# A change to a kernel

A Trainium2 kernel in raw Bass. Each change is traced through the code before it is run; then its result is given, and at the end why.

## The inputs

From the reference program:

~~~python
kernel_name = 'mk_xattn_ffn_d1_seqx_r4_57a114'
~~~

The reference program's inputs, by name, type and shape:

~~~text
x: float32 [2, 1024, 256]
ctx_1024: float32 [2, 77, 256]
mask_BxS2_if1: int32 [2, 77]
L0_xattn_W: float32 [256, 256]
L0_xattn_diagonal: float32 [256]
L0_ffn_in_proj_w: float32 [768, 256]
L0_ffn_in_proj_b: float32 [768]
L0_ffn_out_proj_w: float32 [256, 256]
L0_ffn_out_proj_b: float32 [256]
L0_ffn_ln1_g: float32 [256]
L0_ffn_ln1_b: float32 [256]
L0_ffn_ln2_g: float32 [256]
L0_ffn_ln2_b: float32 [256]
L0_ffn_wg: float32 [256, 8]
L0_ffn_w1: float32 [8, 256, 1024]
L0_ffn_b1: float32 [8, 1024]
L0_ffn_w2: float32 [8, 1024, 256]
L0_ffn_b2: float32 [8, 256]
~~~

## The kernel

This version passes the check below. Parts that the changes do not touch are left out, as marked.

~~~python
from contextlib import ExitStack
import concourse.bass as bass
from concourse import mybir
ALU = mybir.AluOpType
ACT = mybir.ActivationFunctionType
AX = mybir.AxisListType
F32 = mybir.dt.float32
BF16 = mybir.dt.bfloat16
I32 = mybir.dt.int32
P = 128
EPS = 1e-5
NEG = -10000.0
K, V, Q = 0, 1, 2
def block_kernel(nc, x, ctx_in, mask, w_x, diag, w_in, b_in, w_out, b_out, g1, be1, g2, be2,
                 wg, w1, b1, w2, b2, out, xdisp):
    L, N, D = x.shape
    S2 = ctx_in.shape[1]
    E, _, FF = w1.shape
    NJ = N // P
    T = L * NJ
    DC = D // P
    FT = FF // P
    H = 4
    HD = D // H
    CAP = L * N // E
    PW = L * D
    DW = 2 * D + 2
    GATE, TOK = 2 * D, 2 * D + 1
    NTOK = 2 * L * N
    TA0 = NJ - 2
    assert L == 2 and NJ == E and DC == 2 and FT == 8 and NJ % 2 == 0 and CAP == 2 * P
    with ExitStack() as ctx:
        def sb(name, shape, dt=F32):
            return ctx.enter_context(nc.sbuf_tensor(name, shape, dt))
        def sem(name):
            return ctx.enter_context(nc.semaphore(name))
        def bank(name):
            return ctx.enter_context(nc.psum_tensor(name, [P, 512], F32))
# ... lines 39 to 111 left out
        WW = 2 * DC * FF
# ... lines 113 to 123 left out
        before = sb("before", [P, P], BF16)
# ... lines 125 to 128 left out
        xeT = w1T[:, :, :].rearrange("p (b c) n -> p b c n", b=4)
        base = x_sb
        disp_f = disp[:, :, :].rearrange("p t w -> p (t w)")
        zo, zt = disp_f[:, 0:NJ * PW], disp_f[:, NJ * PW:2 * NJ * PW]
        TA, TB, WA, WB, AC, BQ, BV, BK = [bank(n) for n in
                                          ("tpA", "tpB", "w1tA", "w1tB", "w12acc", "psQ", "psVQ", "psKV")]
        xeT_banks, ye_banks, b12_banks = (TA, TB, AC), (BV, BK, BQ), (WA, WB)
        s_xl0, s_xl1, s_xlr = sem("x0_loaded"), sem("x1_loaded"), sem("xrest_loaded")
        s_wx, s_ctx, s_win, s_wo = sem("wx_loaded"), sem("ctx_loaded"), sem("win_loaded"), sem("wo_loaded")
        s_small, s_rows, s_b2 = sem("small_loaded"), sem("rows_loaded"), sem("b2_loaded")
        s_w1 = [sem("w1_loaded0"), sem("w1_loaded1")]
        s_w2 = [sem("w2_loaded0"), sem("w2_loaded1")]
        s_const, s_ident0, s_ident, s_tri, s_zero = sem("const_ready"), sem("ident_zeroed"), sem("ident_ready"), sem("tri_ready"), sem("zero_ready")
        s_wxT, s_woT, s_winT, s_ctxT, s_b1T = [sem(n) for n in ("wxT_psum", "woT_psum", "winT_psum", "ctxT_psum", "b1T_psum")]
        s_setT = sem("setup_transposes_copied")
        s_x2, s_x2n, s_dn, s_nm = sem("x2rep_psum"), sem("x2n_ready"), sem("b1T_ready"), sem("nmask_step")
        s_xn, s_xnTp, s_xnT = sem("xn_ready"), sem("xnT_psum"), sem("xnT_copied")
        s_x1p, s_x1 = sem("x1rep_psum"), sem("x1rep_ready")
        s_scp, s_shift, s_probs = sem("scores_psum"), sem("shifted_ready"), sem("probs_ready")
        s_prTp, s_prT, s_attp, s_xres = sem("probsT_psum"), sem("probsT_copied"), sem("attended_psum"), sem("xres_ready")
        s_h, s_hTp, s_hT, s_hd = sem("h_ready"), sem("hT_psum"), sem("hT_copied"), sem("hdiffT_ready")
        s_qp, s_kp, s_kvd, s_qv = sem("q_v_psum"), sem("k_v_diff_psum"), sem("k_v_diff_copied"), sem("q_v_biased")
        s_pd, s_pe2, s_o = sem("score_diff_ready"), sem("pair_exp_ready"), sem("o_ready")
        s_oTp, s_oT, s_prp = sem("oT_psum"), sem("oT_copied"), sem("projected_psum")
        s_r, s_y1 = sem("r_ready"), sem("y1_ready")
        s_y1Tp, s_y1T, s_lgp, s_lg = sem("y1T_psum"), sem("y1T_copied"), sem("logits_psum"), sem("logits_copied")
        s_wTp, s_wT = sem("w1T_psum"), sem("w1T_copied")
        s_w12p, s_w12, s_bp, s_b12 = sem("w12_psum"), sem("w12_copied"), sem("b12_step"), sem("b12_accumulated")
        s_hb, s_xb, s_y1c = sem("hb_ready"), sem("xb_ready"), sem("y1_kept")
        s_ln = {n: sem(f"ln_{n}_step") for n in "xhybz"}
        s_var = {n: sem(f"var_{n}_ready") for n in "xhybz"}
        s_ve = {n: sem(f"vareps_{n}_ready") for n in "xhybz"}
        s_rs = {n: sem(f"rstd_{n}_ready") for n in "xhybz"}
        s_att = sem("attention_step")
        s_g, s_gsh, s_gex, s_hot, s_pos = sem("router_step"), sem("gate_shifted"), sem("gate_exp"), sem("onehot_ready"), sem("positions_psum")
        s_slot = sem("slots_ready")
        s_zn, s_zw, s_based, s_bst = [sem(n) for n in ("zn_ready", "zw_ready", "base_ready", "base_stored")]
        s_b12p = sem("b12_psum")
        s_b12r = sem("b12_ready")
        s_zd, s_scat, s_xe = sem("dispatch_zeroed"), sem("scattered"), [sem(f"xe_loaded{e}") for e in range(E)]
        s_xeTp, s_xeT, s_yep, s_ye = sem("xeT_psum"), sem("xeT_copied"), sem("ye_psum"), sem("ye_ready")
        s_z, s_nmr, s_zh, s_zg, s_zo, s_out = sem("z_step"), sem("nmr_ready"), sem("z_normed"), sem("zg_ready"), sem("out_rows_ready"), sem("out_stored")
        x_t = x.rearrange("l (j p) d -> p l j d", p=P)
        x_v = x_sb[:, :].rearrange("p (j l d) -> p l j d", l=L, d=D)
        xe_rows = xdisp.rearrange("(e s p) d -> p e s d", s=2, p=P)
        out_rows = out.rearrange("l n d -> (l n) d")
        block = ctx.enter_context(nc.Block())
        def pair(t, j):
            return t[:, bass.ds(j * PW, PW)].rearrange("p (l d) -> p l d", l=L)
        def both(t):
            return t.rearrange("p (l d) -> p l d", l=L)
        @block.sync
        def _(sp):
            for l in range(L):
                sp.dma_start(x_v[:, l, 0:1, :], x_t[:, l, 0:1, :]).then_inc(s_xl0, 16)
            sp.dma_start(w_raw[:, :, :], w_x.rearrange("(c p) d -> p c d", p=P)).then_inc(s_wx, 16)
            sp.dma_start(ctx_sb[:, :, :], ctx_in.rearrange("l s d -> s l d")).then_inc(s_ctx, 16)
            for l in range(L):
                sp.dma_start(x_v[:, l, 1:2, :], x_t[:, l, 1:2, :]).then_inc(s_xl1, 16)
            sp.dma_start(win_raw[:, :, :], w_in.rearrange("(c p) d -> p c d", p=P)).then_inc(s_win, 16)
            sp.dma_start(wo_raw[:, :, :], w_out.rearrange("(c p) d -> p c d", p=P)).then_inc(s_wo, 16)
            sp.dma_start(w1_sb[:, 0, :, :], w1[0].rearrange("(c p) f -> p c f", p=P)).then_inc(s_w1[0], 16)
            sp.dma_start(w2_sb[:, 0, :, :], w2[0].rearrange("(t p) d -> p t d", p=P)).then_inc(s_w2[0], 16)
            for n, v in (("bq", b_in[0:D]), ("bv", b_in[2 * D:3 * D]), ("bo", b_out), ("g1", g1), ("be1", be1), ("g2", g2), ("be2", be2)):
                sp.dma_start(rows[n][:, :], v.partition_broadcast(P)).then_inc(s_rows, 16)
            for l in range(L):
                sp.dma_start(x_v[:, l, 2:NJ, :], x_t[:, l, 2:NJ, :]).then_inc(s_xlr, 16)
            sp.dma_start(w1_sb[:, 1, :, :], w1[1].rearrange("(c p) f -> p c f", p=P)).then_inc(s_w1[1], 16)
            sp.dma_start(w2_sb[:, 1, :, :], w2[1].rearrange("(t p) d -> p t d", p=P)).then_inc(s_w2[1], 16)
            sp.wait_ge(s_zero, 1)
            for q in range(4):
                sp.dma_start(xdisp[q * CAP * 2:(q + 1) * CAP * 2].rearrange("(p r) d -> p (r d)", p=P), zero[:, :]).then_inc(s_zd, 16)
            sp.wait_ge(s_zd, 16 * 4)
            sp.dma_start(b12, b2.rearrange("(a e) d -> a (e d)", a=1)).then_inc(s_b2, 16)
            out_t = out.rearrange("l (j p) d -> p l j d", p=P)
            with sp.Fori(1, NJ // 2) as i:
                for par in range(2):
                    e = i * 2 + par
                    sp.wait_ge(s_w12p, e - 1)
                    sp.dma_start(w1_sb[:, par, :, :], w1[bass.ds(e, 1)].rearrange("e (c p) f -> p (e c) f", p=P)).then_inc(s_w1[par], 16)
                    sp.wait_ge(s_b12, e - 1)
                    sp.dma_start(w2_sb[:, par, :, :], w2[bass.ds(e, 1)].rearrange("e (t p) d -> p (e t) d", p=P)).then_inc(s_w2[par], 16)
                    sp.wait_ge(s_based, e - 1)
                    sp.dma_start(out_t[:, :, bass.ds(e - 2, 1), :].rearrange("p l j d -> p (l j) d"), pair(base, e - 2)).then_inc(s_bst, 16)
            for j in range(NJ - 2, NJ):
                sp.wait_ge(s_based, j + 1)
                sp.dma_start(out_t[:, :, j], pair(base, j)).then_inc(s_bst, 16)
            sp.wait_ge(s_scat, 16 * T)
            sp.wait_ge(s_w12p, E)
            sp.wait_ge(s_b12, E)
            for e in range(E):
                sp.dma_start(slots[:, e, :, :], xe_rows[:, e]).then_inc(s_xe[e], 16)
            sp.wait_ge(s_out, 16 * 2 * E)
        @block.gpsimd
        def _(pool):
            pool.memset(ident[:, :], 0.0).then_inc(s_ident0, 1)
            pool.wait_ge(s_ident0, 1)
            pool.affine_select(out=ident[:, :], in_=ident[:, :], compare_op=ALU.not_equal, fill=1.0, base=0,
                               pattern=[[-1, P]], channel_multiplier=1).then_inc(s_ident, 1)
            pool.memset(epst[:, :], EPS).then_inc(s_const, 1)
            pool.memset(mhalf[:, :], -0.5).then_inc(s_const, 1)
            pool.wait_ge(s_const, 2)
            def rstd(n, j):
                pool.wait_ge(s_var[n], j + 1)
                if n == "z" and j:
                    pool.wait_ge(s_rs[n], j)
                var, dst = (mvz[:, j, :, 1], rsz[:, j, :]) if n == "z" else (mv[n][:, :, 1], rs[n][:, :])
                pool.tensor_tensor(ve[n][:, :], var, epst[:, :], ALU.add).then_inc(s_ve[n], 1)
                pool.wait_ge(s_ve[n], j + 1)
                pool.tensor_tensor(dst, ve[n][:, :], mhalf[:, :], ALU.pow).then_inc(s_rs[n], 1)
            def constants():
                pool.memset(ones[:, :], 1.0).then_inc(s_const, 1)
                pool.memset(onesb[:, :], 1.0).then_inc(s_zw, 1)
                pool.memset(before[:, :], 1.0).then_inc(s_tri, 1)
                pool.wait_ge(s_tri, 1)
                pool.affine_select(out=before[:, :], in_=before[:, :], compare_op=ALU.is_gt, fill=0.0, base=0,
                                   pattern=[[1, P]], channel_multiplier=-1).then_inc(s_const, 1)
                for e in range(E):
                    pool.memset(rev[:, e:e + 1], float(E - e)).then_inc(s_const, 1)
                for t in range(T):
                    pool.memset(tokrow[:, t:t + 1], float(t * P - NTOK)).then_inc(s_const, 1)
            def scatter(t):
                pool.indirect_dma_start(out=xdisp, out_offset=bass.IndirectOffsetOnAxis(ap=slot[:, t:t + 1], axis=0),
                                        in_=disp[:, t, :], in_offset=None,
                                        bounds_check=E * CAP - 1, oob_is_err=False).then_inc(s_scat, 16)
            def without_expert(j):
                pool.wait_ge(s_zn, j - 1)
                pool.tensor_tensor(both(zw[:, :]), both(zn[:, :]), rows["g2"][:, :].unsqueeze(1).broadcast_to([P, L, D]), ALU.mult).then_inc(s_zw, 1)
                pool.wait_ge(s_zw, j)
                pool.tensor_tensor(pair(base, j - 2), both(zw[:, :]),
                                   disp_lj[:, bass.ds(j - 2, 1), :, D:2 * D].rearrange("p j l d -> p (j l) d"), ALU.add).then_inc(s_based, 1)
            def step(j, par, cross, proj, ahead):
                if ahead:
                    rstd("x", j + 1)
                if proj:
                    rstd("y", j - 2)
                    rstd("b", j - 2)
                if cross:
                    rstd("h", j)
                    pool.wait_ge(s_xres, j * L + L)
                    pool.tensor_tensor(disp_lj[:, bass.ds(j, 1), :, D:2 * D].rearrange("p j l d -> p (j l) d"), both(xres[:, :]),
                                       rows["be2"][:, :].unsqueeze(1).broadcast_to([P, L, D]), ALU.add).then_inc(s_xb, 1)
                    pool.wait_ge(s_h, j + 1)
                    pool.tensor_tensor(both(hb[:, par, :]), both(h_sb[:, par % 2, :]), rows["bo"][:, :].unsqueeze(1).broadcast_to([P, L, D]), ALU.add).then_inc(s_hb, 1)
                if proj:
                    without_expert(j)
            rstd("x", 0)
            constants()
            pool.wait_ge(s_rows, 16 * 7)
            step(0, 0, True, False, True)
            pool.wait_ge(s_setT, 3)
            pool.wait_ge(s_wT, 1)
            pool.wait_ge(s_lg, 1)
            pool.wait_ge(s_y1T, 1)
            pool.memset(zero, 0.0).then_inc(s_zero, 1)
            step(1, 1, True, False, True)
            with pool.Fori(1, NJ // 2 - 1) as i:
                for par in range(2):
                    step(i * 2 + par, par, True, True, True)
            step(NJ - 2, 0, True, True, True)
            step(NJ - 1, 1, True, True, False)
            pool.wait_ge(s_zd, 16 * 4)
            pool.wait_ge(s_y1c, NJ - 2)
            pool.wait_ge(s_slot, 1)
# ... lines 293 to 307 left out
            for e in range(E):
# ... lines 309 to 311 left out
                if e == 0:
                    pool.wait_ge(s_bst, 16 * NJ)
                for s in range(2):
                    c = (e * 2 + s) * D
                    pool.indirect_dma_start(out=out_rows, out_offset=bass.IndirectOffsetOnAxis(ap=toki[:, e, s:s + 1], axis=0),
                                            in_=zo[:, c:c + D], in_offset=None,
                                            bounds_check=L * N - 1, oob_is_err=False).then_inc(s_out, 16)
        @block.scalar
        def _(act):
# ... lines 321 to 324 left out
            def copy(dst, src, done):
                act.activation(dst, src, ACT.Copy).then_inc(done, 1)
# ... lines 327 to 334 left out
            for n, b in enumerate((BQ, BV, BK)):
                copy(winT[:, :, n * D:(n + 1) * D], b[:, :].rearrange("p (c o) -> p c o", c=DC), (s_wT, s_setT, s_lg)[n])
            act.wait_ge(s_woT, 1)
            copy(woT[:, :, :].rearrange("p c o -> p (c o)"), TA[:, :], s_y1T)
            def w1T_copy(j, k):
                act.wait_ge(s_wTp, j * 4 + (k + 1))
                b = (WA, WB)[k % 2]
                copy(w1T[:, 2 * k:2 * k + 2, :].rearrange("p t d -> p (t d)"), b[:, :], s_wT)
            def w12_copy(e):
                act.wait_ge(s_w12p, e + 1)
                copy(w12[:, bass.ds(e * (DC * D), DC * D)], AC[:, :], s_w12)
            def gates(n, a, b):
                act.wait_ge(s_gsh, n)
                act.activation(gex[:, a:b, :], gsh[:, a:b, :], ACT.Exp).then_inc(s_gex, 1)
            def hT_copy(j):
                act.wait_ge(s_hTp, j)
                copy(hT[:, :, :].rearrange("p c n -> p (c n)"), TA[:, :], s_hT)
            def oT_copy(j, b=TA):
                act.wait_ge(s_oTp, j - 1)
                copy(oT[:, :, :].rearrange("p c n -> p (c n)"), b[:, :], s_oT)
            def kvd_copy(j):
                act.wait_ge(s_kp, j)
                copy(kvd[:, :], BK[:, :], s_kvd)
            def pair_exp(j):
                act.wait_ge(s_pd, j)
                act.activation(pe2[:, :, :], dm[:, :, :], ACT.Exp, scale=HD ** -0.5).then_inc(s_pe2, 1)
            def y1_copies(j, par):
                act.wait_ge(s_y1Tp, j - 1)
                copy(y1T[:, :, :].rearrange("p c n -> p (c n)"), TA[:, :], s_y1T)
                copy(disp_lj[:, bass.ds(j - 2, 1), :, 0:D].rearrange("p j l d -> p (j l) d"), both(y1[:, par, :]), s_y1c)
            def xnT_copy(j):
                act.wait_ge(s_xnTp, j + 1)
                copy(xnT[:, :, :].rearrange("p c n -> p (c n)"), TB[:, :], s_xnT)
            def x1T_relu(j):
                act.wait_ge(s_x1p, j + 1)
                act.activation(x1T[:, :, :].rearrange("p c n -> p (c n)"), TB[:, :], ACT.Relu).then_inc(s_x1, 1)
            def scores_exp(j):
                act.wait_ge(s_shift, j + 1)
                for l in range(L):
                    last = act.activation(probs[:, l, :], shifted[:, l, :], ACT.Exp, scale=-1.0,
                                          bias=nmax[:, l:l + 1], accum_out=esum[:, l:l + 1])
                last.then_inc(s_probs, 1)
            def probsT_copy(j):
                act.wait_ge(s_prTp, j + 1)
                copy(probsT[:, :], TB[0:S2, 256:512], s_prT)
# ... lines 380 to 394 left out
            with act.Fori(1, NJ // 2) as i:
                for par in range(2):
                    j = i * 2 + par
                    w1T_copy(j - 1, 0)
                    pair_exp(j - 1)
                    w1T_copy(j - 1, 1)
                    hT_copy(j)
                    xnT_copy(j)
                    oT_copy(j)
                    x1T_relu(j)
                    kvd_copy(j)
                    w1T_copy(j - 1, 2)
                    w1T_copy(j - 1, 3)
                    scores_exp(j)
                    probsT_copy(j)
                    y1_copies(j, par)
                    w12_copy(j - 1)
            w1T_copy(E - 1, 0)
            pair_exp(NJ - 1)
            w1T_copy(E - 1, 1)
            hT_copy(NJ)
            gates(1, 0, TA0)
            kvd_copy(NJ)
            oT_copy(NJ)
            w1T_copy(E - 1, 2)
            pair_exp(NJ)
            w1T_copy(E - 1, 3)
            oT_copy(NJ + 1, BQ)
            y1_copies(NJ, 0)
            w12_copy(E - 1)
            y1_copies(NJ + 1, 1)
            gates(2, TA0, T)
            def z_norm(e):
                act.wait_ge(s_nmr, e + 1)
                for s in range(2):
                    c = (e * 2 + s) * D
                    last = act.activation(zo[:, c:c + D], zt[:, c:c + D], ACT.Identity, scale=rsz[:, e, s:s + 1], bias=nmr[:, e, s:s + 1])
                last.then_inc(s_zh, 1)
            for e in range(E + 2):
                if e < E:
                    act.wait_ge(s_xeTp, e + 1)
                    copy(xeT[:, e % 4, :, :].rearrange("p c n -> p (c n)"), xeT_banks[e % 3][:, :], s_xeT)
                if e >= 2:
                    z_norm(e - 2)
        @block.vector
        def _(dve):
            def norm_stats(n, src, j, steps, at, rstd=True):
                for l in range(L):
                    dve.bn_stats(st[n][:, l, :], src[:, l, :]).then_inc(s_ln[n], 1)
                dve.wait_ge(s_ln[n], j * steps + (at + L))
                dve.tensor_copy(counts[:, :], st[n][:, :, 0])
                for l in range(L):
                    last = dve.bn_aggr(mv[n][:, l, :], st[n][:, l, :])
                last.then_inc(s_var[n], 1)
                if rstd:
                    dve.wait_ge(s_rs[n], j + 1)
            def normed(n, dst, src, l):
                return dve.tensor_scalar(dst, src, mv[n][:, l, 0:1], rs[n][:, l:l + 1], ALU.subtract, ALU.mult)
            def cross_in(j):
                norm_stats("x", pair(x_sb, j), j, 2, 0)
                for l in range(L):
                    last = normed("x", xn[:, l * D:(l + 1) * D], x_sb[:, bass.ds(j * PW + l * D, D)], l)
                last.then_inc(s_xn, 1)
            def scores_shift(j):
                dve.wait_ge(s_nm, 1)
                dve.wait_ge(s_scp, j + 1)
                for l in range(L):
                    last = dve.tensor_tensor_reduce(out=shifted[:, l, :], in0=TB[:, l * S2:(l + 1) * S2], in1=nmask[:, l, :],
                                                    scale=1.0, scalar=3.0e38, op0=ALU.add, op1=ALU.min, accum_out=nmax[:, l:l + 1])
                last.then_inc(s_shift, 1)
            def cross_a(j):
                dve.wait_ge(s_probs, j + 1)
                dve.reciprocal(rsum[:, :], esum[:, :]).then_inc(s_ln["h"], 1)
                dve.wait_ge(s_attp, j + 1)
                if not isinstance(j, int) or j > 0:
                    dve.wait_ge(s_xb, j)
                dve.wait_ge(s_ln["h"], j * 3 + 1)
                for l in range(L):
                    dve.scalar_tensor_tensor(xres[:, l * D:(l + 1) * D], TB[:, l * D:(l + 1) * D], rsum[:, l:l + 1],
                                             x_sb[:, bass.ds(j * PW + l * D, D)], ALU.mult, ALU.add).then_inc(s_xres, 1)
                dve.wait_ge(s_xres, j * L + L)
                norm_stats("h", both(xres[:, :]), j, 3, 1, False)
            def cross_b(j, par):
                dve.wait_ge(s_rs["h"], j + 1)
                if not isinstance(j, int) or j > 1:
                    dve.wait_ge(s_hb, j - 1)
                for l in range(L):
                    last = normed("h", h_sb[:, par, l * D:(l + 1) * D], xres[:, l * D:(l + 1) * D], l)
                last.then_inc(s_h, 1)
            def diff(j):
                dve.wait_ge(s_hT, j)
                dve.tensor_tensor(hdT[:, :, :], hT[:, :, 0:P], hT[:, :, P:2 * P], ALU.subtract).then_inc(s_hd, 1)
            NATT = 10
            def attention_bias(j):
                dve.wait_ge(s_qp, j)
                dve.tensor_tensor(qb[:, 0:D], BQ[:, 0:D], rows["bq"][:, :], ALU.add).then_inc(s_att, 1)
                dve.tensor_tensor(qb[:, D:2 * D], BV[:, D:2 * D], rows["bq"][:, :], ALU.add).then_inc(s_att, 1)
                dve.tensor_tensor(v1b[:, :], BV[:, 0:D], rows["bv"][:, :], ALU.add).then_inc(s_qv, 1)
            def attention_a(j):
                base = (j - 1) * NATT
                dve.wait_ge(s_kvd, j)
                dve.wait_ge(s_att, base + 2)
                dve.tensor_tensor(both(prod[:, :]), both(qb[:, :]), kvd[:, 0:D].unsqueeze(1).broadcast_to([P, L, D]), ALU.mult).then_inc(s_att, 1)
                dve.wait_ge(s_att, base + 3)
                dve.tensor_reduce(dsc[:, :], prod[:, :].rearrange("p (g d) -> p g d", d=HD), AX.X, ALU.add).then_inc(s_att, 1)
                dve.wait_ge(s_att, base + 4)
                dve.tensor_scalar(dm[:, 0, :], dsc[:, :], 0.0, None, ALU.min).then_inc(s_att, 1)
                dve.tensor_scalar(dm[:, 1, :], dsc[:, :], -1.0, 0.0, ALU.mult, ALU.min).then_inc(s_pd, 1)
            def attention_b(j):
                base = (j - 1) * NATT
                dve.wait_ge(s_pe2, j)
                dve.tensor_tensor(psum2[:, :], pe2[:, 0, :], pe2[:, 1, :], ALU.add).then_inc(s_att, 1)
                dve.wait_ge(s_att, base + 6)
                dve.reciprocal(prec[:, :], psum2[:, :]).then_inc(s_att, 1)
                dve.wait_ge(s_att, base + 7)
                dve.tensor_tensor(pr[:, :], pe2[:, 0, :], prec[:, :], ALU.mult).then_inc(s_att, 1)
                dve.wait_ge(s_att, base + 8)
                for l in range(L):
                    dve.tensor_tensor(prod[:, l * D:(l + 1) * D].rearrange("p (h d) -> p h d", d=HD),
                                             kvd[:, D:2 * D].rearrange("p (h d) -> p h d", d=HD),
                                             pr[:, l * H:(l + 1) * H].unsqueeze(2).broadcast_to([P, H, HD]), ALU.mult).then_inc(s_att, 1)
                dve.wait_ge(s_att, base + 10)
                if not isinstance(j, int) or j > 1:
                    dve.wait_ge(s_oTp, j - 1)
                for l in range(L):
                    dve.tensor_tensor(o_sb[:, l * D:(l + 1) * D], prod[:, l * D:(l + 1) * D], v1b[:, :], ALU.add).then_inc(s_o, 1)
            def project_a(j, par, b=TA):
                dve.wait_ge(s_prp, j - 1)
                dve.wait_ge(s_hb, j - 1)
                dve.tensor_tensor(r_sb[:, :], b[:, :], hb[:, par, :], ALU.add).then_inc(s_r, 1)
                dve.wait_ge(s_r, j - 1)
                norm_stats("y", both(r_sb[:, :]), j - 2, 4, 0, False)
            def project_b(j, par):
                dve.wait_ge(s_var["y"], j - 1)
# ... lines 529 to 537 left out
                dve.wait_ge(s_y1, j - 1)
                norm_stats("b", both(y1[:, par, :]), j - 2, 2, 0, False)
            def base_norm(j, par):
                dve.wait_ge(s_rs["b"], j - 1)
                if not isinstance(j, int) or j > 2:
                    dve.wait_ge(s_zw, j - 1)
                for l in range(L):
                    last = normed("b", zn[:, l * D:(l + 1) * D], y1[:, par, l * D:(l + 1) * D], l)
                last.then_inc(s_zn, 1)
            def logits_copy(j):
                dve.wait_ge(s_lgp, j - 1)
                dve.tensor_copy(logits[:, :, bass.ds(j - 2, 1), :].rearrange("p l j e -> p (l j) e"),
                                BK[:, 0:L * E].rearrange("p (l e) -> p l e", l=L)).then_inc(s_lg, 1)
            def bias_sum(e, loaded, par):
# ... lines 552 to 562 left out
                dve.tensor_tensor(odd, odd, b12t[:, :], ALU.add).then_inc(s_b12, 1)
            def step(j, loaded, par, last=False):
                diff(j)
                if not last:
# ... lines 567 to 613 left out
            def then(ins):
                n[0] += 1
                ins.then_inc(s_g, 1)
                dve.wait_ge(s_g, n[0])
            def choose(k, a, b):
                lg = logits[:, :, :, :].rearrange("p l j e -> p (l j) e")[:, a:b, :]
                wide = lambda t: t.unsqueeze(2).broadcast_to([P, b - a, E])
                revb = rev[:, :].unsqueeze(1).broadcast_to([P, b - a, E])
                dve.wait_ge(s_lg, (NJ - 1, NJ + 1)[k - 1])
                then(dve.tensor_reduce(gmax[:, a:b], lg, AX.X, ALU.max))
                then(dve.tensor_tensor(ismax[:, a:b, :], lg, wide(gmax[:, a:b]), ALU.is_ge))
                dve.tensor_tensor(gsh[:, a:b, :], lg, wide(gmax[:, a:b]), ALU.subtract).then_inc(s_gsh, 1)
                then(dve.tensor_tensor(rank[:, a:b, :], ismax[:, a:b, :], revb, ALU.mult))
                then(dve.tensor_reduce(first[:, a:b], rank[:, a:b, :], AX.X, ALU.max))
                dve.tensor_tensor(hot[:, a:b, :], revb, wide(first[:, a:b]), ALU.is_equal).then_inc(s_hot, 1)
            def route(k, a, b):
# ... lines 630 to 637 left out
                then(dve.tensor_reduce(loc[:, a:b], posh[:, a:b, :], AX.X, ALU.add))
                dve.tensor_scalar(over[:, a:b], loc[:, a:b], float(CAP), float(2 * E * CAP), ALU.is_ge, ALU.mult).then_inc(s_g, 1)
                n[0] += 1
                then(dve.scalar_tensor_tensor(slotf[:, a:b], first[:, a:b], -float(CAP), loc[:, a:b], ALU.mult, ALU.add))
                dve.scalar_tensor_tensor(slot[:, a:b], slotf[:, a:b], float(E * CAP), over[:, a:b], ALU.add, ALU.add).then_inc(s_slot, 1)
            diff(NJ)
            dve.wait_ge(s_const, 2 + 2 + E + T)
# ... lines 645 to 651 left out
            project_a(NJ + 1, 1, BQ)
            base_norm(NJ, 0)
            logits_copy(NJ)
            project_b(NJ + 1, 1)
            logits_copy(NJ + 1)
            choose(2, TA0, T)
            route(2, TA0, T)
            base_norm(NJ + 1, 1)
            bias_sum(E - 1, NJ // 2 * 16, 1)
            dve.wait_ge(s_b2, 16)
            for k in range(4):
                dve.wait_ge(s_b12p, k + 1)
                dve.tensor_tensor(b12[:, k * 512:(k + 1) * 512], b12_banks[k % 2][0:1, :], b12[:, k * 512:(k + 1) * 512], ALU.add).then_inc(s_b12r, 1)
            def expert_sum(e):
                dve.wait_ge(s_yep, e + 1)
                dve.tensor_scalar(toki[:, e, :], slots[:, e, :, TOK], float(NTOK), None, ALU.add).then_inc(s_z, 1)
                for s in range(2):
                    c = (e * 2 + s) * D
                    dve.scalar_tensor_tensor(zt[:, c:c + D], ye_banks[e % 3][:, s * D:(s + 1) * D], slots[:, e, s, GATE:GATE + 1],
                                             slots[:, e, s, 0:D], ALU.mult, ALU.add).then_inc(s_z, 1)
                dve.wait_ge(s_z, e * 3 + 3)
                for s in range(2):
                    c = (e * 2 + s) * D
                    dve.bn_stats(st["z"][:, s, :], zt[:, c:c + D]).then_inc(s_ln["z"], 1)
                dve.wait_ge(s_ln["z"], e * 2 + 2)
                for s in range(2):
                    last = dve.bn_aggr(mvz[:, e, s, :], st["z"][:, s, :])
                last.then_inc(s_var["z"], 1)
            def minus_mean_rstd(e):
                dve.wait_ge(s_var["z"], e + 1)
                dve.wait_ge(s_rs["z"], e + 1)
                dve.scalar_tensor_tensor(nmr[:, e, :], mvz[:, e, :, 0], -1.0, rsz[:, e, :], ALU.mult, ALU.mult).then_inc(s_nmr, 1)
            def expert_out(e):
                zs = both(zo[:, e * 2 * D:(e + 1) * 2 * D])
                dve.wait_ge(s_zh, e + 1)
                dve.tensor_tensor(zs, zs, rows["g2"][:, :].unsqueeze(1).broadcast_to([P, 2, D]), ALU.mult).then_inc(s_zg, 1)
                dve.wait_ge(s_zg, e + 1)
                dve.tensor_tensor(zs, zs, slots[:, e, :, D:2 * D], ALU.add).then_inc(s_zo, 1)
            for e in range(E + 2):
                if e < E:
                    expert_sum(e)
                if e >= 2:
                    expert_out(e - 2)
                if 1 <= e <= E:
                    minus_mean_rstd(e - 1)
        @block.tensor
        def _(pe):
            pe.wait_ge(s_ident, 1)
            pe.wait_ge(s_wx, 16)
            for c in range(DC):
                for h in range(DC):
                    last = pe.transpose(TB[:, c * D + h * P:c * D + (h + 1) * P], w_raw[:, h, c * P:(c + 1) * P], ident[:, :])
            last.then_inc(s_wxT, 1)
            pe.wait_ge(s_ctx, 16)
            for c in range(DC):
                for l in range(L):
                    last = pe.transpose(WA[:, (c * L + l) * S2:(c * L + l + 1) * S2], ctx_sb[:, l, c * P:(c + 1) * P], ident[0:S2, 0:S2])
            last.then_inc(s_ctxT, 1)
            pe.wait_ge(s_small, 64)
            for t in range(FT):
                last = pe.transpose(AC[:, t * E:(t + 1) * E], b1_sb[:, t * P:(t + 1) * P], ident[0:E, 0:E])
            pe.transpose(AC[:, FT * E:FT * E + DC], diag_sb[:, :], ident[0:DC, 0:DC]).then_inc(s_b1T, 1)
            pe.wait_ge(s_setT, 2)
            for h in range(DC):
                for c in range(DC):
                    last = pe.matmul(WB[:, h * L * S2:(h + 1) * L * S2], wT[:, c, h * P:(h + 1) * P], ctxT[:, c, :], start=(c == 0), stop=(c == DC - 1))
            last.then_inc(s_x2, 1)
            pe.wait_ge(s_win, 16)
            for n, b in enumerate((BQ, BV, BK)):
                for c in range(DC):
                    for a in range(DC):
                        o = ((n + 1) % 3) * DC + a
                        last = pe.transpose(b[:, c * D + a * P:c * D + (a + 1) * P], win_raw[:, o, c * P:(c + 1) * P], ident[:, :])
                last.then_inc(s_winT, 1)
            pe.wait_ge(s_wo, 16)
            for c in range(DC):
                for a in range(DC):
# ... lines 729 to 731 left out
            pe.wait_ge(s_setT, 3)
            pe.wait_ge(s_wT, 1)
            pe.wait_ge(s_y1T, 1)
            pe.wait_ge(s_lg, 1)
            pe.wait_ge(s_dn, 1)
            pe.wait_ge(s_w12, 1)
            def w1_transpose(e, k, par):
                b = (WA, WB)[k % 2]
                pe.wait_ge(s_wT, e * 4 + (k if k >= 2 else 1))
                for a in range(2):
                    for c in range(DC):
                        last = pe.transpose(b[:, a * D + c * P:a * D + (c + 1) * P], w1_sb[:, par, c, (2 * k + a) * P:(2 * k + a + 1) * P], ident[:, :])
                last.then_inc(s_wTp, 1)
            def w12_part(c, t0, t1, par):
                for t in range(t0, t1):
                    last = pe.matmul(AC[:, c * D:(c + 1) * D], w1T[:, t, c * P:(c + 1) * P], w2_sb[:, par, t, :], start=(t == 0), stop=(t == FT - 1))
                return last
            def w12_begin(e, loaded, par):
                pe.wait_ge(s_w2[par], loaded)
                pe.wait_ge(s_w12, e + 1)
                pe.wait_ge(s_wT, e * 4 + 2)
                w12_part(0, 0, 2, par)
            def transposes(b, src):
                for c in range(DC):
                    for l in range(L):
                        last = pe.transpose(b[:, (c * L + l) * P:(c * L + l + 1) * P], src[:, l * D + c * P:l * D + (c + 1) * P], ident[:, :])
                return last
            def query_value(j):
                pe.wait_ge(s_hT, j)
                if not isinstance(j, int) or j > 1:
                    pe.wait_ge(s_qv, j - 1)
                for c in range(DC):
                    pe.matmul(BQ[:, 0:D], hT[:, c, 0:P], winT[:, c, Q * D:(Q + 1) * D], start=(c == 0), stop=(c == DC - 1))
                for c in range(DC):
                    last = pe.matmul(BV[:, :], hT[:, c, P:2 * P], winT[:, c, V * D:(Q + 1) * D], start=(c == 0), stop=(c == DC - 1))
                last.then_inc(s_qp, 1)
            def key_value_diff(j):
                pe.wait_ge(s_hd, j)
                if not isinstance(j, int) or j > 1:
                    pe.wait_ge(s_kvd, j - 1)
                    pe.wait_ge(s_lg, j - 1)
                for c in range(DC):
                    last = pe.matmul(BK[:, :], hdT[:, c, :], winT[:, c, K * D:(V + 1) * D], start=(c == 0), stop=(c == DC - 1))
                last.then_inc(s_kp, 1)
            def out_projection(j, b=TA):
                pe.wait_ge(s_oT, j - 1)
                for l in range(L):
                    for c in range(DC):
                        last = pe.matmul(b[:, l * D:(l + 1) * D], oT[:, c, l * P:(l + 1) * P], woT[:, c, :], start=(c == 0), stop=(c == DC - 1))
                last.then_inc(s_prp, 1)
            def y1_transposes(j, par):
                pe.wait_ge(s_y1, j - 1)
                transposes(TA, y1[:, par, :]).then_inc(s_y1Tp, 1)
            def router_logits(j):
                pe.wait_ge(s_y1T, j)
                for l in range(L):
                    for c in range(DC):
                        last = pe.matmul(BK[:, l * E:(l + 1) * E], y1T[:, c, l * P:(l + 1) * P], wg_sb[:, c, :], start=(c == 0), stop=(c == DC - 1))
                last.then_inc(s_lgp, 1)
            def xn_transposes(j):
                pe.wait_ge(s_xn, j + 1)
                if not isinstance(j, int) or j > 0:
                    pe.wait_ge(s_xres, j * L)
                transposes(TB, xn[:, :]).then_inc(s_xnTp, 1)
            def x1_rep(j):
                pe.wait_ge(s_xnT, j + 1)
                for h in range(DC):
                    for c in range(DC):
                        last = pe.matmul(TB[:, h * L * P:(h + 1) * L * P], wT[:, c, h * P:(h + 1) * P], xnT[:, c, :], start=(c == 0), stop=(c == DC - 1))
                last.then_inc(s_x1p, 1)
            def scores(j):
                pe.wait_ge(s_x1, j + 1)
                for l in range(L):
                    for c in range(DC):
                        last = pe.matmul(TB[:, l * S2:(l + 1) * S2], x1T[:, c, l * P:(l + 1) * P], x2n[:, c, l * S2:(l + 1) * S2], start=(c == 0), stop=(c == DC - 1))
                last.then_inc(s_scp, 1)
            def probs_transposes(j):
                pe.wait_ge(s_probs, j + 1)
                for l in range(L):
                    last = pe.transpose(TB[0:S2, 256 + l * P:256 + (l + 1) * P], probs[:, l, :], ident[:, :])
                last.then_inc(s_prTp, 1)
            def attended(j):
                pe.wait_ge(s_prT, j + 1)
                for l in range(L):
                    last = pe.matmul(TB[:, l * D:(l + 1) * D], probsT[:, l * P:(l + 1) * P], ctx_sb[:, l, :], start=True, stop=True)
                last.then_inc(s_attp, 1)
            def h_transposes(j, par):
                pe.wait_ge(s_h, j)
                if not isinstance(j, int) or j > 1:
                    pe.wait_ge(s_y1T, j - 1)
                transposes(TA, h_sb[:, 1 - par, :]).then_inc(s_hTp, 1)
            def o_transposes(j, b=TA):
                pe.wait_ge(s_o, j * L - L)
                transposes(b, o_sb[:, :]).then_inc(s_oTp, 1)
            def step(j, loaded, par):
                e = j - 1
                b = 1 - par
                pe.wait_ge(s_w1[b], loaded)
                w1_transpose(e, 0, b)
                w1_transpose(e, 1, b)
                w12_begin(e, loaded, b)
                h_transposes(j, par)
                xn_transposes(j)
                query_value(j)
                o_transposes(j)
                x1_rep(j)
                key_value_diff(j)
                out_projection(j)
                w1_transpose(e, 2, b)
                w1_transpose(e, 3, b)
                w12_part(0, 2, 4, b)
                scores(j)
                pe.wait_ge(s_wT, e * 4 + 5)
                w12_part(0, 4, 8, b)
                probs_transposes(j)
                w12_part(1, 0, 4, b)
                attended(j)
                y1_transposes(j, par)
                w12_part(1, 4, 8, b).then_inc(s_w12p, 1)
                pe.wait_ge(s_kvd, j)
                router_logits(j)
            def places(k, a, b):
                pe.wait_ge(s_hot, k)
                if k == 1:
                    pe.wait_ge(s_xres, NJ * L)
                    pe.matmul(TB[:, T * E:T * E + 1], before[:, :], onesb[:, 0:1], start=True, stop=True)
                pe.matmul(TB[:, a * E:b * E], before[:, :], hot[:, a:b, :].rearrange("p t e -> p (t e)"), start=True, stop=False)
                for t in range(b - 1):
                    f = max(t + 1, a)
                    last = pe.matmul(TB[:, f * E:b * E].rearrange("p (t e) -> p t e", e=E), onesb[:, :],
                                     hot[:, t:t + 1, :].broadcast_to([P, b - f, E]), start=False, stop=(t == b - 2))
                last.then_inc(s_pos, 1)
            xn_transposes(0)
            pe.wait_ge(s_w1[0], 16)
            w1_transpose(0, 0, 0)
            x1_rep(0)
            w1_transpose(0, 1, 0)
            scores(0)
            w12_begin(0, 16, 0)
            probs_transposes(0)
            w1_transpose(0, 2, 0)
            attended(0)
            w1_transpose(0, 3, 0)
            w12_part(0, 2, 4, 0)
            xn_transposes(1)
            pe.wait_ge(s_wT, 5)
            w12_part(0, 4, 6, 0)
            x1_rep(1)
            w12_part(0, 6, 8, 0)
            h_transposes(1, 1)
            scores(1)
            query_value(1)
            key_value_diff(1)
            probs_transposes(1)
            w12_part(1, 0, 2, 0)
            attended(1)
            w12_part(1, 2, 8, 0).then_inc(s_w12p, 1)
            with pe.Fori(1, NJ // 2) as i:
                for par in range(2):
                    step(i * 2 + par, i * 16 + par * 16, par)
            pe.wait_ge(s_w1[1], NJ // 2 * 16)
            w1_transpose(E - 1, 0, 1)
            w1_transpose(E - 1, 1, 1)
            w12_begin(E - 1, NJ // 2 * 16, 1)
            h_transposes(NJ, 0)
            query_value(NJ)
            places(1, 0, TA0)
            key_value_diff(NJ)
            o_transposes(NJ)
            w1_transpose(E - 1, 2, 1)
            out_projection(NJ)
            w1_transpose(E - 1, 3, 1)
            w12_part(0, 2, 4, 1)
            pe.wait_ge(s_wT, E * 4 + 1)
            w12_part(0, 4, 8, 1)
            pe.wait_ge(s_qv, NJ)
            o_transposes(NJ + 1, BQ)
            w12_part(1, 0, 2, 1)
            out_projection(NJ + 1, BQ)
            y1_transposes(NJ, 0)
            w12_part(1, 2, 4, 1)
            pe.wait_ge(s_kvd, NJ)
            router_logits(NJ)
            w12_part(1, 4, 8, 1).then_inc(s_w12p, 1)
            y1_transposes(NJ + 1, 1)
            pe.wait_ge(s_lg, NJ)
            router_logits(NJ + 1)
            places(2, TA0, T)
            pe.wait_ge(s_b12, E)
            for k in range(4):
                if k >= 2:
                    pe.wait_ge(s_b12r, k - 1)
                b = b12_banks[k % 2]
                pe.matmul(b[0:1, :], ones[:, 0:1], b12p[:, k * 512:(k + 1) * 512], start=True, stop=True).then_inc(s_b12p, 1)
            def slots_transposed(e):
                pe.wait_ge(s_xe[e], 16)
                if e >= 3:
                    pe.wait_ge(s_xeT, e - 2)
                for c in range(DC):
                    for s in range(2):
                        last = pe.transpose(xeT_banks[e % 3][:, (c * 2 + s) * P:(c * 2 + s + 1) * P],
                                            slots[:, e, s, c * P:(c + 1) * P], ident[:, :])
                last.then_inc(s_xeTp, 1)
            pe.wait_ge(s_slot, 2)
            pe.wait_ge(s_w12, E + 1)
            pe.wait_ge(s_lg, NJ + 1)
            pe.wait_ge(s_r, NJ)
            slots_transposed(0)
            slots_transposed(1)
            for e in range(E):
                if e + 2 < E:
                    slots_transposed(e + 2)
                pe.wait_ge(s_xeT, e + 1)
                if e >= 3:
                    pe.wait_ge(s_z, (e - 2) * 3)
                if e % 2 == 0:
                    pe.wait_ge(s_b12r, e // 2 + 1)
                for s in range(2):
                    ye = ye_banks[e % 3][:, s * D:(s + 1) * D]
                    pe.matmul(ye, ones[0:1, :], b12[:, e * D:(e + 1) * D], start=True, stop=False)
                    for c in range(DC):
                        last = pe.matmul(ye, xeT[:, e % 4, c, s * P:(s + 1) * P],
                                         w12[:, (e * DC + c) * D:(e * DC + c + 1) * D], start=False, stop=(c == DC - 1))
                last.then_inc(s_yep, 1)
_INS = ["x", "ctx_1024", "mask_BxS2_if1", "L0_xattn_W", "L0_xattn_diagonal", "L0_ffn_in_proj_w", "L0_ffn_in_proj_b",
        "L0_ffn_out_proj_w", "L0_ffn_out_proj_b", "L0_ffn_ln1_g", "L0_ffn_ln1_b", "L0_ffn_ln2_g", "L0_ffn_ln2_b",
        "L0_ffn_wg", "L0_ffn_w1", "L0_ffn_b1", "L0_ffn_w2", "L0_ffn_b2"]
def kernel(**inputs):
    import numpy as np
    import concourse.bacc as bacc
    from concourse.bass_utils import run_bass_kernel_spmd as run
    nc = bacc.Bacc("TRN2", target_bir_lowering=False, num_devices=1)
    arrays, args = {}, []
    for name in _INS:
        a = np.ascontiguousarray(inputs[name])
        arrays["in_" + name] = a
        args.append(nc.dram_tensor("in_" + name, a.shape, mybir.dt.from_np(a.dtype), kind="ExternalInput").ap())
    shape = inputs["x"].shape
    args.append(nc.dram_tensor("out_x", shape, F32, kind="ExternalOutput").ap())
    args.append(nc.dram_tensor("slot_rows", [shape[0] * shape[1], 2 * shape[2] + 2], F32, kind="Internal").ap())
    block_kernel(nc, *args)
    r = run(nc, [arrays], core_ids=[0])
    return r.results[0]["out_x"]
~~~

## The check

Each version is built for the chip and then run in the instruction-level simulator with its race detector on. The run must end, and the outputs must be finite and agree with the reference within bounds. A version can fail by a data race, a semaphore race, a deadlock, NaN or inf, wrong values, a read of memory that it has not written, or a refusal by the build. The simulator fills memory that was never written with NaN and refuses most reads of bytes that still belong to an earlier tile.

## Change 1, to the kernel above

~~~diff
--- before.py
+++ after.py
@@ -210,14 +210,15 @@
                     sp.dma_start(w2_sb[:, par, :, :], w2[bass.ds(e, 1)].rearrange("e (t p) d -> p (e t) d", p=P)).then_inc(s_w2[par], 16)
                     sp.wait_ge(s_based, e - 1)
                     sp.dma_start(out_t[:, :, bass.ds(e - 2, 1), :].rearrange("p l j d -> p (l j) d"), pair(base, e - 2)).then_inc(s_bst, 16)
-            for j in range(NJ - 2, NJ):
-                sp.wait_ge(s_based, j + 1)
-                sp.dma_start(out_t[:, :, j], pair(base, j)).then_inc(s_bst, 16)
+            sp.wait_ge(s_based, NJ - 1)
+            sp.dma_start(out_t[:, :, NJ - 2], pair(base, NJ - 2)).then_inc(s_bst, 16)
             sp.wait_ge(s_scat, 16 * T)
             sp.wait_ge(s_w12p, E)
             sp.wait_ge(s_b12, E)
             for e in range(E):
                 sp.dma_start(slots[:, e, :, :], xe_rows[:, e]).then_inc(s_xe[e], 16)
+            sp.wait_ge(s_based, NJ)
+            sp.dma_start(out_t[:, :, NJ - 1], pair(base, NJ - 1)).then_inc(s_bst, 16)
             sp.wait_ge(s_out, 16 * 2 * E)
         @block.gpsimd
         def _(pool):
@@ -430,12 +431,12 @@
                     c = (e * 2 + s) * D
                     last = act.activation(zo[:, c:c + D], zt[:, c:c + D], ACT.Identity, scale=rsz[:, e, s:s + 1], bias=nmr[:, e, s:s + 1])
                 last.then_inc(s_zh, 1)
-            for e in range(E + 2):
+            for e in range(E + 3):
                 if e < E:
                     act.wait_ge(s_xeTp, e + 1)
                     copy(xeT[:, e % 4, :, :].rearrange("p c n -> p (c n)"), xeT_banks[e % 3][:, :], s_xeT)
-                if e >= 2:
-                    z_norm(e - 2)
+                if e >= 3:
+                    z_norm(e - 3)
         @block.vector
         def _(dve):
             def norm_stats(n, src, j, steps, at, rstd=True):
@@ -832,6 +833,8 @@
                 w12_begin(e, loaded, b)
                 h_transposes(j, par)
                 xn_transposes(j)
+                pe.wait_ge(s_wT, e * 4 + 3)
+                w12_part(0, 2, 4, b)
                 query_value(j)
                 o_transposes(j)
                 x1_rep(j)
@@ -839,7 +842,6 @@
                 out_projection(j)
                 w1_transpose(e, 2, b)
                 w1_transpose(e, 3, b)
-                w12_part(0, 2, 4, b)
                 scores(j)
                 pe.wait_ge(s_wT, e * 4 + 5)
                 w12_part(0, 4, 8, b)
@@ -894,6 +896,8 @@
             w1_transpose(E - 1, 1, 1)
             w12_begin(E - 1, NJ // 2 * 16, 1)
             h_transposes(NJ, 0)
+            pe.wait_ge(s_wT, (E - 1) * 4 + 3)
+            w12_part(0, 2, 4, 1)
             query_value(NJ)
             places(1, 0, TA0)
             key_value_diff(NJ)
@@ -901,7 +905,6 @@
             w1_transpose(E - 1, 2, 1)
             out_projection(NJ)
             w1_transpose(E - 1, 3, 1)
-            w12_part(0, 2, 4, 1)
             pe.wait_ge(s_wT, E * 4 + 1)
             w12_part(0, 4, 8, 1)
             pe.wait_ge(s_qv, NJ)
@@ -917,6 +920,7 @@
             pe.wait_ge(s_lg, NJ)
             router_logits(NJ + 1)
             places(2, TA0, T)
+            pe.wait_ge(s_scat, 16 * (T - 3))
             pe.wait_ge(s_b12, E)
             for k in range(4):
                 if k >= 2:
@@ -936,11 +940,11 @@
             pe.wait_ge(s_w12, E + 1)
             pe.wait_ge(s_lg, NJ + 1)
             pe.wait_ge(s_r, NJ)
-            slots_transposed(0)
-            slots_transposed(1)
+            for e in range(3):
+                slots_transposed(e)
             for e in range(E):
-                if e + 2 < E:
-                    slots_transposed(e + 2)
+                if e + 3 < E:
+                    slots_transposed(e + 3)
                 pe.wait_ge(s_xeT, e + 1)
                 if e >= 3:
                     pe.wait_ge(s_z, (e - 2) * 3)
~~~

### Trace

1. The diff, in order.
   - Sync: the store of base row NJ-1 moves behind the slot loads (s_based, s_bst, `slots`).
   - Scalar: `z_norm` lags by three trips (zo, zt, xeT, s_zh).
   - Tensor `step`: `w12_part(0, 2, 4, b)` moves up behind a new s_wT wait (AC, w1T).
   - Tensor tail: the same for expert E-1.
   - Tensor: a new `pe.wait_ge(s_scat, 16 * (T - 3))` before the b12 matmuls.
   - Tensor: three slot transposes run ahead instead of two (banks TA, TB, AC).

2. Constants. `DC == 2` gives D=256. `CAP == 2 * P` gives L*N/E=256, and N=NJ*P with NJ=E holds that for any E. The four 512-column pieces of b12 cover E*D=2048, so E=NJ=8, T=16, DW=514 and PW=512.

3. Early w12 part. Does w1T[2..3] exist when it is read? s_wT gets 1 from winT, then one per `w1T_copy`. After copy k=1 of expert e it is 4e+3. The new wait is 4e+3: 7 for e=1, 19 for e=4, and 31 for e=7 in the tail. The w2 load was waited for in `w12_begin`. AC columns 0:256 receive t=0,1, then 2,3, then 4..7, in program order. The c=1 group opens only after c=0 has closed, so its start flag clears no open group. The values stand.

4. Can the new s_wT wait block? Scalar runs `w1T_copy(j - 1, 0)`, `pair_exp(j - 1)`, `w1T_copy(j - 1, 1)`. `pair_exp(j-1)` needs s_pd j-1 from Vector. Vector's `step(j)` opens with `diff(j)`, which needs `hT_copy(j)`, and Scalar does that later still. So the s_pd increment has to come before `diff(j)`, and its PE inputs (key_value_diff j-1) are in the earlier step. The PE has by then issued both transposes. There is no cycle.

5. Three transposes ahead. Banks 0, 1, 2 are TA, TB, AC. The waits s_slot 2, s_w12 E+1, s_lg NJ+1 and s_r NJ still stand in front of all three. `slots_transposed(3)` at e=0 waits for s_xeT 1, the copy of expert 0 out of TA; number 4 waits for 2; number 7 at e=4 waits for 5. Each bank is emptied first.

6. xeT has four slots. Does copy 4 overwrite slot 0 while the PE reads it? Scalar waits s_xeTp 5. Transpose 4 is issued in PE trip 1, after the matmuls of expert 0. The Trainium skill's tensor engine page states that matmuls start and complete in program order, so slot 0 has been read. Copy 7 likewise follows expert 3.

7. Lagged `z_norm`. Vector trip 2 runs `expert_out(0)` and needs s_zh 1. Scalar gives it in trip 3, after copy 3. Transpose 3 is issued in PE trip 0, after the copy of expert 0. s_nmr 1 comes from Vector trip 1. At the end Scalar trip 10 does `z_norm(7)`, and Vector trip 9 does `expert_out(7)` after s_nmr 8 at trip 8. All eight are produced and no cycle appears.

8. The moved store. s_based NJ-1 covers row 6 and s_based NJ covers row 7. Pool waits `s_bst, 16 * NJ` before the final scatter, so all eight stores still land before out rows are overwritten. That count is a total over all stores, so arrival order does not matter.

9. What else did the old s_based wait order? `without_expert(NJ + 1)` reads the D:2D part of disp for j=7. Token numbering `t * P` and the (l j) order of logits give t=7 and 15. Row t=7 covers flat columns 7*514+256=3854 to 4110. zt begins at NJ*PW=4096, and `expert_sum(0)` writes 4096..4608. The 14 columns 4096..4109 overlap. Formerly s_based NJ preceded the slot loads, hence s_xe, the PE, s_yep and that write. Now the slot loads wait only for s_scat, s_w12p and s_b12. Whether Pool's read precedes the scatters lies in the left-out lines 293 to 307. The printed Vector lines wait on Pool next at s_rs["z"] 1, after `expert_sum(0)` and `expert_sum(1)`. A data race stays possible but is not settled by the printed lines.

10. The new s_scat wait. Every scatter does `.then_inc(s_scat, 16)`, sixteen of them, 256 in all. The only earlier printed reader waits for the total, 16*T=256. The new wait is 208. Can it be met by something other than the first 13 scatters? Vector posts s_slot twice: tiles 0..5, then tiles 6..15. Ten scatters belong to the second batch, so 208 falls inside it, seven in. `scatter` itself has no wait between one DMA and the next.

11. Is there an order among those ten? The Trainium skill's DMA page says the sixteen engines finish independently and each adds its own +1, and that a wait at an intermediate total with several DMAs in flight on one semaphore can pass on later DMAs' early increments. So 208 can be reached with scatters 13, 14 and 15 contributing while an earlier one is incomplete. Different increments can meet the same wait. Elsewhere the kernel waits on totals (s_rows 112, s_zd 64, s_bst 128) or uses separate semaphores such as `s_xe[e]` and `s_w1[par]`.

12. Does the wait cycle, or guard data? Scatters depend on route(2), whose `places(2, TA0, T)` precedes the wait on PE, so no deadlock is seen. The b12 matmuls read `ones` and `b12p`, not scattered rows, so the loose wait exposes no values. The fault is on the semaphore alone.

13. Weighing. Values, banks and cycles close. Two suspicions remain: the partial s_scat wait, visible in printed lines and independent of schedule, and the possible zt/disp overlap, which comes later and depends on unseen lines. The forecast is a semaphore race at the PE's wait for 208. A pass would need the detector to treat the scatters as ordered on one queue, and Pool's base read to precede the experts.

Verdict before the run: it fails with a semaphore race (chance of passing: 30 in 100).

### Result

The version failed with a semaphore race.

~~~text
SemaphoreRace: PE (I-2457) waits for semaphore $204 scattered >= 208, which can be met by Pool (I-392) (incremented it to 16), Pool (I-395) (incremented it to 32), Pool (I-398) (incremented it to 48), Pool (I-417) (incremented it to 64), Pool (I-420) (incremented it to 80), Pool (I-423) (incremented it to 96), Pool (I-432) (incremented it to 112), Pool (I-435) (incremented it to 128), Pool (I-438) (incremented it to 144), Pool (I-441) (incremented it to 160), Pool (I-444) (incremented it to 176), Pool (I-447) (incremented it to 192), Pool (I-450) (incremented it to 208) and also by Pool (I-417) (incremented it to 64), Pool (I-420) (incremented it to 80), Pool (I-423) (incremented it to 96), Pool (I-432) (incremented it to 112), Pool (I-435) (incremented it to 128), Pool (I-438) (incremented it to 144), Pool (I-441) (incremented it to 160), Pool (I-444) (incremented it to 176), Pool (I-44
~~~

## Trying a fix

Steps 10 and 11 found it: PE's wait for `scattered` >= 208 (`16 * (T - 3)`) can take increments of any of Pool's scatters; the message is cut. It must count all 256. Step 9's overlap, likely unordered, needs Vector to wait for `s_based` NJ before writing `zt`.

~~~diff
--- before.py
+++ after.py
@@ -689,4 +689,5 @@
                 dve.wait_ge(s_zg, e + 1)
                 dve.tensor_tensor(zs, zs, slots[:, e, :, D:2 * D], ALU.add).then_inc(s_zo, 1)
+            dve.wait_ge(s_based, NJ)
             for e in range(E + 2):
                 if e < E:
@@ -921,5 +922,5 @@
             router_logits(NJ + 1)
             places(2, TA0, T)
-            pe.wait_ge(s_scat, 16 * (T - 3))
+            pe.wait_ge(s_scat, 16 * T)
             pe.wait_ge(s_b12, E)
             for k in range(4):
~~~

At 256 every scatter is counted, so no other set of increments meets the wait. Its slots come from places(2), issued earlier on PE. The Vector wait restores the order that the moved store took away; its `s_zn` 8 comes from base_norm(NJ + 1), earlier on Vector. The printed lines show no cycle. What remains is a deadlock or buffer overlap in left-out lines 293 to 307 or the allocations, which seems unlikely. Chance of passing: 87 in 100.

The patched version passed the check.

The run confirms that, with both edits in, the check passes; it was not run on a chip. Waiting for all 256 cures the ambiguous count but adds order that the b12 matmuls do not need, and gives up their start before the last scatters. The Vector wait was not tested alone, and its need was a guess at lines 293 to 307. "It must count all 256" is too strong, since a version without this PE wait, as before the change, has no ambiguous count there either. "Its slots come from places(2)" is false for tiles 0 to 5, which come from `places(1, 0, TA0)`, also earlier on PE.

## Why change 1 failed

The rule is that an increment which a wait did not count is safe when it is ordered after the wait, or after the increments that the wait counted. The scatters left out of 208 are ordered after neither. The Trainium skill's DMA page supports it: the engines of a DMA finish independently, and an intermediate count does not show which data has landed. Before the change the only printed wait on this semaphore was Sync's, for its total.

On a chip the ambiguous wait by itself exposes no bytes in the printed code. The b12 matmuls read `ones` and `b12p`, and before the change they ran behind `pe.wait_ge(s_b12, E)` without this wait. In the failing version the slot loads still wait for `16 * T`. The reported race is thus a checker objection only.

The trace in hindsight. One sentence of step 9 is too strong: the slot loads do not wait only for s_scat, s_w12p and s_b12, because `sp.wait_ge(s_based, NJ - 1)` also stands before them on the same queue. It does not cover row 7, so the step's argument is unchanged. Steps 10 and 11 decided the case, and both hold.

Step 9's overlap recounts to 3854..4110 against `zt` from 4096, 14 columns. The patched version orders that write behind Pool's read with `dve.wait_ge(s_based, NJ)` before the expert loop. Whether it was a live race in the failing version rests on left-out lines 293 to 307, and no run tested it alone. Step 10's absence of waits between scatters is shown only inside `scatter`. The results settle the semaphore doubt and leave the overlap open.

To carry over. When a change adds a wait on a semaphore that several DMAs in flight increment, check that every increment which its value does not count is ordered after the wait or after the increments that it does count. If some are ordered after neither, count them too, give the DMAs that are meant a semaphore of their own, or leave the wait out where it guards nothing.
